# A change to a kernel

A Trainium2 kernel in raw Bass. Each change is traced through the code before it is run; then its result is given, and at the end why.

## The inputs

From the reference program:

~~~python
kernel_name = 'mk_xattn_ffn_d2_seqx_r4_5add20'
~~~

The reference program's inputs, by name, type and shape:

~~~text
x: float32 [4, 512, 256]
ctx_1024: float32 [4, 512, 256]
L0_xattn_W_diff: float32 [256, 256]
L0_xattn_b_diff: float32 [256]
L0_xattn_ln_g: float32 [256]
L0_xattn_ln_b: float32 [256]
L0_xattn_W1: float32 [1024, 256]
L0_xattn_b1: float32 [1024]
L0_xattn_W2: float32 [256, 1024]
L0_xattn_b2: float32 [256]
L0_ffn_W_in: float32 [256, 256]
L0_ffn_b_in: float32 [256]
L0_ffn_W_gate: float32 [256, 8]
L0_ffn_b_gate: float32 [8]
L0_ffn_W1: float32 [8, 256, 1024]
L0_ffn_b1: float32 [8, 1024]
L0_ffn_W2: float32 [8, 1024, 256]
L0_ffn_b2: float32 [8, 256]
L0_ffn_W_out: float32 [256, 256]
L0_ffn_b_out: float32 [256]
L1_xattn_Wq: float32 [256, 256]
L1_xattn_bq: float32 [256]
L1_xattn_Wk: float32 [256, 256]
L1_xattn_bk: float32 [256]
L1_xattn_Wv: float32 [256, 256]
L1_xattn_bv: float32 [256]
L1_xattn_Wo: float32 [256, 256]
L1_xattn_bo: float32 [256]
L1_ffn_w_red: float32 [256, 16]
L1_ffn_wg: float32 [8, 16]
L1_ffn_W1: float32 [8, 256, 512]
L1_ffn_b1: float32 [8, 512]
L1_ffn_W2: float32 [8, 512, 256]
L1_ffn_b2: float32 [8, 256]
~~~

## The kernel

This version passes the check below. Parts that the changes do not touch are left out, as marked.

~~~python
import numpy as np
import concourse.bass as bass
from concourse import mybir
from contextlib import ExitStack
from itertools import islice
F32 = mybir.dt.float32
F32R = mybir.dt.float32r
F16 = mybir.dt.float16
I32 = mybir.dt.int32
U32 = mybir.dt.uint32
ALU = mybir.AluOpType
ACT = mybir.ActivationFunctionType
AX = mybir.AxisListType
NB, TB, P, D = 4, 4, 128, 256
NT = NB * TB
S = 512
# ... lines 17 to 22 left out
WS = 64.0
K = 1024
# ... lines 25 to 30 stand in the diff
        self.eng, self.seen = eng, {}
    def wait_ge(self, sem, value):
        if value > self.seen.get(sem.name, 0):
            self.eng.wait_ge(sem, value)
            self.seen[sem.name] = value
class Steps:
    def __init__(self, sem):
        self.sem, self.n, self.last = sem, {}, None
# ... lines 39 to 42 left out
class Bank:
    def __init__(self, ap, full, out, use):
        self.ap, self.full, self.out = ap, full, out
        self.mm, self.ev, self.before = (full, use), (out, use), (out, use - 1)
class Ring:
# ... lines 48 to 50 left out
    def take(self):
        n, i = divmod(self.at, len(self.banks))
        self.at += 1
        return Bank(*self.banks[i], self.base[i] + n + 1)
    def skip(self, n):
        self.at += n
    def rest(self, w):
        assert self.at == self.total, (self.at, self.total)
        for i, (_, _, out) in enumerate(self.banks):
# ... lines 60 to 68 left out
    for _ in main:
# ... lines 70 to 74 left out
    for side, _ in sides:
        weave(side if drain else None)
def pause(n):
    for _ in range(n):
        yield
# ... lines 80 to 84 left out
class Zone:
    def __init__(self, nc, start, length):
        self.nc, self.start, self.end, self.at = nc, start, start + length, start
    def __call__(self, name, *shape, dt=F32):
        t = self.nc.alloc_sbuf_tensor_at(name, list(shape), dt, offset=self.at)
        n = 2 if dt == F16 else 4
        for s in shape[1:]:
            n *= s
        self.at += n + (-n) % 32
        assert self.at <= self.end, (name, shape, self.at - self.end)
        return t
def build(nc, a, out):
    ctx = ExitStack()
    with ctx:
        sems = {}
        def sem(name):
            if name not in sems:
                sems[name] = ctx.enter_context(nc.semaphore("s_" + name))
            return sems[name]
        b0 = nc.sbuf_base + (-nc.sbuf_base) % 64
        PZ = Zone(nc, b0, 40 * K)
        WA = Zone(nc, PZ.end, 20 * K)
        SZ = Zone(nc, WA.end, 19 * K)
        MZ = Zone(nc, SZ.end, 128 * K)
        assert MZ.end <= nc.sbuf_usable_end
        X = PZ("X", 128, NT, D)
        ident, identh = PZ("ident", 128, 128), PZ("identh", 128, 128, dt=F16)
# ... lines 112 to 128 left out
        WdT = WA("WdT", 128, 2, D)
# ... lines 130 to 135 left out
        LNZ = Zone(nc, SZ.start + 16 * K, 3 * K)
        lnx, lnq, lno = ([stats(LNZ, f"{k}{i}", 4) for i in range(2)] for k in "xqo")
        sums = [LNZ(f"sums{i}", 128, 8) for i in range(2)]
        rr8 = [LNZ(f"r{i}", 128, 24) for i in range(2)]
        rinv = [LNZ(f"rinv{i}", 128, 4) for i in range(2)]
        TZ = Zone(nc, LNZ.at, LNZ.end - LNZ.at)
        tv, trash = TZ("tv", 128, 2, NT), TZ("trash", 128, N0)
        prow, qrow, qmask = TZ("prow", 128, 8), TZ("qrow", 128, 4), TZ("qmask", 128, 2, E)
        gi0, di0, gi1, di1 = (TZ(n, 128, k) for n, k in (("gi0", N0), ("di0", N0), ("gi1", N1), ("di1", N1)))
        TQ, TC, LQ, LC = (MZ(n, 128, 4, D) for n in ("TQ", "TC", "LQ", "LC"))
# ... lines 146 to 154 stand in the diff
        Q = [MZ(f"Q{i}", 128, 4, D) for i in range(3)]
        HT = [MZ(f"HT{i}", 128, 2, 2, S, dt=F16) for i in range(2)]
        gt_at = MZ.at
        G32 = [MZ(f"G32_{i}", 128, S) for i in range(4)]
        GT = [MZ(f"GT{i}", 128, 2, S, dt=F16) for i in range(8)]
        FZ = Zone(nc, MZ.at, MZ.end - MZ.at)
        gz = Zone(nc, gt_at, 40 * K)
        KVC = [gz(f"KVC{i}", 128, 2, S) for i in range(2)]
# ... lines 163 to 166 left out
        SRS = [nc.alloc_sbuf_tensor_at(f"SRs{i}", [128, CH], F32, offset=o) for i, o in enumerate(stage)]
        lgz, top, idxu = FZ("lgz", 128, NT, E), FZ("top", 128, NT, 8), FZ("idxu", 128, NT, 8)
        lnm = [stats(FZ, f"m{i}", 4) for i in range(2)]
        XZ = Zone(nc, SZ.start, 16 * K)
# ... lines 171 to 174 left out
        SRW = [nc.alloc_sbuf_tensor_at(f"SRW{i}", [128, CH], F32, offset=WA.start + 4 * i * K) for i in range(3)]
# ... lines 176 to 249 left out
        BZ = Zone(nc, bc_off, 5 * K)
# ... lines 251 to 256 left out
        HZ1 = Zone(nc, MZ.start + 16 * K, 16 * K)
        HL1 = HZ1("HL1", 128, 4, 2 * D, dt=F16)
        R1 = Routing(1, 1, N1, HZ1, HZ1, tei1, gi1, di1)
        VA_off = MZ.start + 80 * K
        SR1 = [nc.alloc_sbuf_tensor_at(f"SR1_{i}", [128, CH], F32, offset=VA_off + 4 * K * i) for i in range(2)]
        SR2 = [nc.alloc_sbuf_tensor_at(f"SR2_{i}", [128, CH], F32, offset=VA_off + 4 * K * i) for i in range(4)]
        XT1 = nc.alloc_sbuf_tensor_at("XT1", [128, 2, S], F32, offset=QHL_off)
        XR1 = nc.alloc_sbuf_tensor_at("XR1", [16, S], F32, offset=MT_off)
        EZ1 = Split2(Zone(nc, WA.start, 18 * K), Zone(nc, SZ.start, 16 * K))
        b2m1 = EZ1("b2m1", 128, E * D)
        E1 = Experts(1, [[o, o + 8 * K] for o in (MZ.start + 32 * K, MZ.start + 48 * K)] + [[MZ.start + 64 * K, last_zone]], 4, N1, ACT.Gelu, b1m1, b2m1, tei1, EZ1)
        GB1 = [nc.alloc_sbuf_tensor_at(f"GB1_{i}", [128, 4, D], F32, offset=MZ.start + 4 * i * K) for i in range(NB)]
# ... lines 269 to 272 left out
        cv = a["ctx_1024"].rearrange("b (t p) d -> b p t d", p=128)
# ... lines 274 to 280 stand in the diff
            ring_of[name] = ids, [uses.get(BANK[i], 0) for i in ids], total
            for k, i in enumerate(ids):
# ... lines 283 to 302 left out
        splits = dict(a=(cut(*W1x, a["W1T"].rearrange("p c n -> p (c n)")) + cut(*W2x, a["W2T"].rearrange("p c n -> p (c n)")), SR0, turn(4, 3)),
# ... lines 304 to 307 left out
        for tag in "ampno":
            chunks, _, turns = splits[tag]
# ... lines 310 to 335 left out
        def order(p):
# ... lines 337 to 396 left out
            for _ in range(2):
# ... lines 398 to 406 left out
        def sync_program(sync):
# ... lines 408 to 410 left out
            def load(name, o, i):
                n[name] = n.get(name, 0) + 16
                return sync.dma_start(o, i).then_inc(sem("d_" + name), 16)
            def start():
# ... lines 415 to 420 stand in the diff
                    load("wp", bc[:, i, :], a[name].partition_broadcast(128))
            def kv_load(b):
                if b >= 2:
                    w.wait_ge(sem("d_vw"), 16 * (b - 1))
# ... lines 425 to 431 stand in the diff
            def loads2():
# ... lines 433 to 438 left out
                load("wb", ioj[:, :], a["ioj"])
# ... lines 440 to 451 stand in the diff
                chunks, ring, turns = splits[tag]
# ... lines 453 to 548 left out
            def attend(b, tails):
# ... lines 550 to 559 left out
                for n in range(32):
                    s2.extend([S2.take(), S2.take()])
                    yield
                    if n in (12, 20, 28):
                        M.skip(1)
                    yield
                tails[b] = tail() if b < NB - 1 else pause(24)
            def gate(b):
                yield from pause(GAP)
                for n in (GAP, GAP, GAP + 1):
                    M.skip(1)
                    yield from pause(n)
                M.skip(1)
                yield from pause(GAP + 1)
                for _ in range(2):
                    M.skip(1)
# ... lines 576 to 580 left out
            def finish():
                all_out(w, E1)
                for b in range(NB):
                    load(f"g{b}", GB1[b][:, :, :], E1.outs[b * S:b * S + S].rearrange("(t p) d -> p t d", p=128))
                for t in range(3, NT, 4):
# ... lines 586 to 592 stand in the diff
                       attend_done=attend_done, finish=finish))
        def tensor_program(pe):
# ... lines 595 to 601 stand in the diff
                for i, t in enumerate(tiles):
                    ins = pe.transpose(k.ap[0:t.shape[1], i * 128:(i + 1) * 128], t, ident[:, :])
                ins.then_inc(k.full, 1)
                return k
            def pre(b):
                yield from pause(12)
                for c in range(2):
                    w.wait_ge(sem("d_ident"), 16)
                    w.wait_ge(sem("dif"), b + 1)
                    transpose4(T, [TQ[:, t, c * 128:(c + 1) * 128] for t in range(4)])
                    yield
                for c in range(2):
                    w.wait_ge(sem("lgr"), b + 1)
                    lt[b] = transpose4(T, [LQ[:, t, c * 128:(c + 1) * 128] for t in range(4)])
                    yield
            def s_exp(b):
                w.wait_ge(*lt[b].ev)
                for mc in range(4):
                    k = Sx.take()
                    w.wait_ge(*k.before)
                    for c in range(2):
                        ins = pe.matmul(k.ap, LT[b % 2][:, c, mc * 128:(mc + 1) * 128], DT[b % 2][:, c, :], start=c == 0, stop=c == 1)
                    ins.then_inc(k.full, 1)
                    yield
# ... lines 626 to 658 stand in the diff
                yield
            def mlp(b):
# ... lines 661 to 663 left out
                for hc in range(8):
                    k = Sx.take()
                    w.wait_ge(*k.before)
                    seq = [(W1x[x], i, c) for x, i in ((0, 0), (1, 0), (0, 1)) for c in range(2)]
                    for n, (wt, i, c) in enumerate(seq):
                        off = c * H0 + hc * 128
                        ins = pe.matmul(k.ap, wt[:, off:off + 128], HT[b % 2][:, i, c, :], start=n == 0, stop=n == 5)
                    ins.then_inc(k.full, 1)
                    yield
                w.wait_ge(*lo_token("a"))
                for t in range(4):
                    k = Y.take()
                    w.wait_ge(*k.before)
                    for hc in range(8):
                        w.wait_ge(sem("g_lo"), 8 * b + hc + 1)
                        for n, (i, x) in enumerate(((0, 0), (0, 1), (1, 0))):
                            ins = pe.matmul(k.ap[:, 0:D], GT[hc][:, i, t * 128:(t + 1) * 128], W2x[x][:, hc * D:(hc + 1) * D],
                                            start=hc == 0 and n == 0, stop=hc == 7 and n == 2)
                    ins.then_inc(k.full, 1)
                    yield
                yield
            def project(r, src, wi, c):
                k = r.take()
                w.wait_ge(*k.before)
                for kk in range(2):
                    ins = pe.matmul(k.ap[:, 0:S], Wqkv[:, wi, kk, c * 128:(c + 1) * 128], src[:, kk, :], start=kk == 0, stop=kk == 1)
                ins.then_inc(k.full, 1)
            def kv(b):
                w.wait_ge(sem(f"d_ctt{b % 2}"), 16 * (b // 2 + 1))
                w.wait_ge(sem("d_wc"), 16)
# ... lines 694 to 699 stand in the diff
                    for kk in range(2):
                        ins = pe.matmul(k.ap[:, 0:D], KVC[b % 2][:, kk, t * 128:(t + 1) * 128], Wqkv[:, 2, kk, :], start=kk == 0, stop=kk == 1)
                    ins.then_inc(k.full, 1)
                    yield
            def moe_pre(b):
                yield from pause(MP)
                w.wait_ge(sem("d_wb"), 9 * 16)
                w.wait_ge(sem("xn"), b + 1)
                for c in range(2):
                    kx = transpose4(T, [XN[:, t, c * 128:(c + 1) * 128] for t in range(4)])
# ... lines 710 to 712 left out
                for t in range(4):
                    kh = Y.take()
                    w.wait_ge(*kh.before)
                    for c in range(2):
                        ins = pe.matmul(kh.ap[:, 0:D], xt[:, c, t * 128:(t + 1) * 128], Win[:, c, :], start=c == 0, stop=c == 1)
                    ins.then_inc(kh.full, 1)
# ... lines 719 to 721 left out
                for c in range(2):
                    kx = transpose4(T, [XN[:, t, c * 128:(c + 1) * 128] for t in range(4)])
# ... lines 724 to 726 left out
                w.wait_ge(*k.before)
# ... lines 728 to 730 left out
                ins.then_inc(k.full, 1)
# ... lines 732 to 737 left out
            def tables():
                k = Y.take()
                w.wait_ge(*k.before)
# ... lines 741 to 743 left out
                pe.matmul(k.ap[:, 128:136], U[:, :], ones[:, 0:8], start=True, stop=True).then_inc(k.full, 1)
            def ranks(r, b, y):
                k = y.take()
                w.wait_ge(*k.before)
# ... lines 748 to 757 left out
                pe.matmul(k.ap[:, 4 * E:5 * E], oh[:, :], r.Mc[:, :], start=False, stop=True).then_inc(k.full, 1)
            def place(r, b, y):
                k = y.take()
                w.wait_ge(*k.before)
# ... lines 762 to 765 left out
                ins.then_inc(k.full, 1)
                placed_at[r.L] = k.ev
            def route(r):
# ... lines 769 to 774 left out
                w.wait_ge(*k1.before)
                w.wait_ge(sem(f"sel{r.L}"), 1)
                pe.matmul(k1.ap[0:1, 0:r.n], oh[:, 0:1], r.le[:, :], start=True, stop=True).then_inc(k1.full, 1)
                w.wait_ge(*k2.before)
                w.wait_ge(*placed_at[r.L])
                pe.matmul(k2.ap[:, 0:r.n], r.V[:, :], r.sel[:, :], start=True, stop=True).then_inc(k2.full, 1)
            def experts(M):
# ... lines 782 to 785 left out
                def load(j):
                    k = eX.take()
                    w.wait_ge(*k.before)
                    w.wait_ge(sem("idh"), 1)
                    w.wait_ge(*tile_dma("x", L, j))
                    kh = k.ap.bitcast(F16).rearrange("p (c n) -> p c n", c=8)
                    for c in range(4):
                        ins = pe.transpose(kh[:, c, :], M.xr[j % 4][:, c * 128:(c + 1) * 128], identh[:, :])
                    ins.then_inc(k.full, 1)
                    return k
                def up(j):
# ... lines 797 to 799 left out
                    for hc in range(hc_n):
                        if hc % 4 == 0:
                            k = eU.take()
                            w.wait_ge(*k.before)
# ... lines 804 to 809 left out
                        if h4 == 3:
                            ins.then_inc(k.full, 1)
                        yield
                def down(j):
# ... lines 814 to 816 left out
                    w.wait_ge(*k.before)
                    for hc in range(hc_n):
# ... lines 819 to 823 left out
                        if hc == hc_n - 1:
                            ins.then_inc(k.full, 1)
# ... lines 826 to 843 left out
            def combine(b):
# ... lines 845 to 850 left out
                for t in range(4):
                    k = cY.take()
                    w.wait_ge(*k.before)
                    for c in range(2):
                        ins = pe.matmul(k.ap[:, 0:D], MT[b % 2][:, c, t * 128:(t + 1) * 128], Wout[:, c, :], start=c == 0, stop=c == 1)
                    ins.then_inc(k.full, 1)
# ... lines 857 to 869 left out
            def maxima(b, ahead=None):
                for half in range(2):
                    w.wait_ge(*q_loaded(b))
                    w.wait_ge(sem(f"d_ks{b % 2}{half}"), 96 * (b // 2 + 1))
                    for t in range(4):
                        for s in range(4 * half, 4 * half + 4):
                            k = psum_m.take()
                            w.wait_ge(*k.before)
# ... lines 878 to 880 left out
                            ins.then_inc(k.full, 1)
# ... lines 882 to 886 left out
            def attend(b, tails):
                box = {}
                def av(q):
                    g, kc = divmod(q, 4)
                    if kc == 0:
                        box["o"] = o.take()
                        w.wait_ge(*box["o"].before)
# ... lines 894 to 900 left out
                    ins.then_inc(box["o"].full if kc == 3 else sem("av"), 1)
                    if kc == 3:
                        box[g] = box["o"]
                def norm(g, r):
                    w.wait_ge(*box[g].ev)
                    k = r.take()
                    w.wait_ge(*k.before)
                    for t in range(4):
                        ins = pe.transpose(k.ap[:, t * 128:(t + 1) * 128], OS[g % 2][:, t * 128:(t + 1) * 128], ident[:, :])
                    ins.then_inc(k.full, 1)
                    return k
                w.wait_ge(sem(f"d_one{b % 2}"), 32)
                for n in range(32):
                    g, kc, s = n // 8, n % 8 // 2, n // 8 * 2 + n % 2
                    w.wait_ge(sem(f"d_qm{b % 2}{g // 2}"), 32 * (b // 2 + 1))
                    for j in range(2):
                        k = S2.take()
                        w.wait_ge(*k.before)
                        pe.matmul(k.ap, KS[b % 2][64 * j:64 * j + 49, s, kc * 128:(kc + 1) * 128], QS[b % 3][64 * j:64 * j + 49, s, :],
                                  start=True, stop=True).then_inc(k.full, 1)
# ... lines 921 to 929 left out
                def tail():
# ... lines 931 to 942 left out
                    for t in range(4):
                        k = r.take()
                        w.wait_ge(*k.before)
# ... lines 946 to 948 left out
                        ins.then_inc(k.full, 1)
# ... lines 950 to 952 left out
            def wg_norm():
                k = psum_m.take()
                w.wait_ge(*k.before)
                w.wait_ge(sem("wgn"), 1)
                pe.transpose(k.ap[0:16, 0:E], wgt[:, 32:48], ident[0:E, 0:E]).then_inc(k.full, 1)
            def gate(b):
# ... lines 959 to 965 left out
                w.wait_ge(*k.before)
                for c in range(2):
                    ins = pe.matmul(k.ap[0:16, 0:S], wred[:, c, :], XT1[:, c, :], start=c == 0, stop=c == 1)
                ins.then_inc(k.full, 1)
# ... lines 970 to 973 left out
                w.wait_ge(*k.before)
                for t in range(4):
                    ins = pe.matmul(k.ap[:, t * E:(t + 1) * E], XR1[:, t * 128:(t + 1) * 128], wgT[:, :], start=True, stop=True)
                ins.then_inc(k.full, 1)
# ... lines 978 to 983 left out
            order(dict(start=nop, kv_load=nop, loads1=nop, loads2=nop, pre=pre, s_exp=s_exp, rest=rest, mlp=mlp, kv=kv, split=skip_split,
# ... lines 985 to 987 left out
        def scalar_program(act):
            w = Waits(act)
            T, Sx, Y, psum_m = ring("T"), ring("S"), ring("Y"), ring("M")
# ... lines 991 to 993 left out
            def read_out(r, dst, f=ACT.Copy, view=lambda x: x, **kw):
                k = r.take()
                w.wait_ge(*k.mm)
                act.activation(dst, view(k.ap), f, **kw).then_inc(k.out, 1)
# ... lines 998 to 1007 stand in the diff
                ins.then_inc(sem("tanh"), 1)
# ... lines 1009 to 1011 left out
                for src, dst, o in ((TQ, LQ, 0), (TC, LC, 4)):
# ... lines 1013 to 1017 left out
                for c in range(2):
                    read_out(T, DT[i][:, c, :])
                    yield
                for c in range(2):
                    read_out(T, LT[i][:, c, :])
                    yield
            def s_exp(b):
                for mc in range(4):
# ... lines 1026 to 1040 stand in the diff
                if b == 0:
                    for c in range(2):
# ... lines 1043 to 1045 left out
                for hc in range(8):
                    k = Sx.take()
                    w.wait_ge(*k.mm)
# ... lines 1049 to 1057 left out
            def kv(b):
                w.wait_ge(sem("d_wp"), 8 * 16)
                for c in range(2):
                    k = Sx.take()
                    w.wait_ge(*k.mm)
                    w.wait_ge(sem(f"d_kw{c}"), 16 * b)
# ... lines 1064 to 1071 stand in the diff
                if tag == "p":
                    w.wait_ge(sem("x1"), NB)
                    w.wait_ge(*lo_token("m"))
                for i, (_, hi, _) in enumerate(chunks):
# ... lines 1076 to 1084 left out
            def moe_pre(b):
                yield from pause(MP)
                xt = XTH[:, :, :].rearrange("p a n -> p (a n)").rearrange("p (c n) -> p c n", c=2)
                for c in range(2):
                    read_out(T, xt[:, c, :])
# ... lines 1090 to 1118 left out
            def experts(M):
# ... lines 1120 to 1125 left out
                for j in range(M.n):
# ... lines 1127 to 1129 left out
                    for g in range(hc_n // 4):
                        x = j * (hc_n // 4) + g
                        k = eU.take()
                        w.wait_ge(*k.mm)
# ... lines 1134 to 1141 left out
            def combine(b):
                yield
                for t in range(4):
                    tt = 4 * b + t
                    w.wait_ge(sem(f"d_g{b}"), 32)
                    w.wait_ge(sem("ww"), 1)
                    act.activation(MO[b % 2][:, t, :], GB[b][:, t, 0, :], ACT.Copy, scale=ww[:, 0, tt:tt + 1]).then_inc(sem("mo_a"), 1)
# ... lines 1149 to 1154 left out
            def qprep(b):
# ... lines 1156 to 1166 left out
                for c in range(2):
                    k = psum_m.take()
                    w.wait_ge(*k.mm)
# ... lines 1170 to 1180 left out
            def attend(b, tails):
                for n in range(32):
# ... lines 1183 to 1185 left out
                    for i in range(2):
                        k = S2.take()
                        w.wait_ge(*k.mm)
# ... lines 1189 to 1212 left out
            def gate(b):
# ... lines 1214 to 1224 left out
                w.wait_ge(*k.mm)
# ... lines 1226 to 1237 left out
        def vector_program(v):
            w, c = Waits(v), Steps(sem)
            T, Sx, Y, psum_m = ring("T"), ring("S"), ring("Y"), ring("M")
            cY, R = ring("cY"), ring("R")
            def rsqrt(x, n, tmp, parts=128):
# ... lines 1243 to 1248 left out
                for _ in range(3):
# ... lines 1250 to 1255 left out
            def ln_stats(tiles, of, ready=None):
                st, mv, ve, tmp = of
                for i, t in enumerate(tiles):
# ... lines 1259 to 1271 left out
            def start():
# ... lines 1273 to 1279 stand in the diff
                v.memset(VAB[:, :, :, 16:32], 0.0).then_inc(*c.up("v"))
# ... lines 1281 to 1283 left out
            f_done = {}
            def pre(b):
# ... lines 1286 to 1293 left out
                w.wait_ge(sem("tanh"), b + 1)
                v.tensor_scalar(r[:, 0:8], sums[i][:, :], 0.499, 128.0 + 1e-8, ALU.mult, ALU.add).then_inc(*c.up("v"))
# ... lines 1296 to 1304 left out
                for src, o in ((TQ, 0), (TC, 4)):
# ... lines 1306 to 1309 left out
                v.tensor_tensor(TQ[:, :, :], TQ[:, :, :], TC[:, :, :], ALU.subtract).then_inc(*c.up("dif"))
                yield from pause(3)
                for _ in range(4):
                    T.take()
                    yield
            def s_exp(b):
                for mc in range(4):
                    Sx.take()
                    yield
            def rest(b):
                i, q, z = b % 2, Q[b % 3], UZ
                w.wait_ge(sem("qb"), b + 1)
                for t in range(4):
                    k = Y.take()
# ... lines 1324 to 1346 stand in the diff
                    v.tensor_scalar(z[:, :, cc * 128:(cc + 1) * 128], k.ap.rearrange("p (t n) -> p t n", t=4), pp[:, cc:cc + 1], pp[:, 2 + cc:3 + cc],
# ... lines 1348 to 1355 left out
            def mlp(b):
# ... lines 1357 to 1362 left out
                for t in range(4):
                    k = Y.take()
                    w.wait_ge(*k.mm)
                    v.scalar_tensor_tensor(out=q[:, t, :], in0=k.ap[:, 0:D], scalar=1.0 / WS, in1=q[:, t, :], op0=ALU.mult, op1=ALU.add).then_inc(k.out, 1)
                    o.append(k.ev)
# ... lines 1368 to 1378 left out
            def kv(b):
                for cc in range(2):
                    k = Sx.take()
                    w.wait_ge(sem("k_hi"), 2 * b + cc + 1)
                    w.wait_ge(sem(f"d_kw{cc}"), 16 * b)
# ... lines 1384 to 1389 stand in the diff
                    w.wait_ge(sem("d_vw"), 16 * b)
                    v.tensor_tensor(VAB[:, t, :, 0:16], k.ap[:, 0:D].rearrange("p (h d) -> p h d", d=16), bv.rearrange("p (h d) -> p h d", d=16),
                                    ALU.add).then_inc(k.out, 1)
                    yield
            def split(tag):
                chunks, bufs, turns = splits[tag]
                yield
                for i, (_, hi, lo) in enumerate(chunks):
# ... lines 1398 to 1403 left out
            def moe_pre(b):
# ... lines 1405 to 1410 left out
                T.skip(2)
                yield from pause(2)
                w.wait_ge(sem("d_wb"), 9 * 16)
                for t in range(4):
                    k = Y.take()
                    w.wait_ge(*k.mm)
# ... lines 1417 to 1419 left out
                T.skip(2)
                yield from pause(2)
                k = Y.take()
                w.wait_ge(*k.mm)
# ... lines 1424 to 1441 left out
            def tables():
# ... lines 1443 to 1446 left out
                w.wait_ge(*k.mm)
# ... lines 1448 to 1482 left out
            def place(r, b, y):
                k, ns, last = y.take(), r.ns, b == NB - 1
                ranks = k.ap[:, 0:4 * E].rearrange("p (t e) -> p t e", e=E)
                w.wait_ge(*k.mm)
# ... lines 1487 to 1528 left out
            def placed(r, b, y):
                k = y.take()
                w.wait_ge(*k.mm)
                if b == 0:
                    v.tensor_copy(r.V[:, :], k.ap[:, 0:128]).then_inc(k.out, 1)
                else:
                    w.wait_ge(*placed_at[r.L])
                    v.tensor_tensor(r.V[:, :], k.ap[:, 0:128], r.V[:, :], ALU.add).then_inc(k.out, 1)
                placed_at[r.L] = k.ev
            def route(r):
# ... lines 1539 to 1543 left out
                w.wait_ge(*k2.mm)
# ... lines 1545 to 1549 left out
                w.wait_ge(*k1.mm)
# ... lines 1551 to 1575 left out
            def experts(M):
# ... lines 1577 to 1579 left out
                def load(j):
                    k = eX.take()
                    w.wait_ge(*k.mm)
                    v.tensor_copy(M.xt[j % 2][:, :, :], k.ap.bitcast(F16)[:, 0:4 * TOK].rearrange("p (c n) -> p c n", c=4)).then_inc(k.out, 1)
# ... lines 1584 to 1592 left out
                def down(j):
# ... lines 1594 to 1599 left out
                    w.wait_ge(*k.mm)
# ... lines 1601 to 1626 left out
            def combine(b):
                yield
                for t in range(4):
                    tt = 4 * b + t
                    w.wait_ge(sem("mo_a"), tt + 1)
# ... lines 1632 to 1637 left out
                for t in range(4):
                    k = cY.take()
                    w.wait_ge(*k.mm)
# ... lines 1641 to 1644 left out
            x2_done, x3_done, placed_at = {}, {}, {}
# ... lines 1646 to 1664 left out
            def maxima(b, ahead=None):
                mx = MXB[b % 2]
                for half in range(2):
                    for t in range(4):
                        for s in range(4 * half, 4 * half + 4):
                            k = psum_m.take()
                            w.wait_ge(*k.mm)
# ... lines 1672 to 1675 left out
                    w.wait_ge(*k.mm)
# ... lines 1677 to 1679 left out
            def attend(b, tails):
                cxv = CX[:, :, :].rearrange("p a n -> p (a n)").rearrange("p (t h d) -> p t h d", t=4, h=NH)
                def norm(g, r):
                    k, rc = r.take(), RC[g % 2]
                    w.wait_ge(*k.mm)
# ... lines 1685 to 1694 left out
                def tail():
# ... lines 1696 to 1700 left out
                    for cc in range(2):
                        k = r.take()
                        if cc and b == NB - 1:
                            w.wait_ge(*k.mm)
# ... lines 1705 to 1707 left out
                    for t in range(4):
                        k = r.take()
                        w.wait_ge(*k.mm)
# ... lines 1711 to 1714 left out
            def wg_norm():
# ... lines 1716 to 1730 left out
                w.wait_ge(*k.mm)
                v.tensor_copy(wgT[:, :], k.ap[0:16, 0:E]).then_inc(k.out, 1)
            def gate(b):
# ... lines 1734 to 1748 left out
                w.wait_ge(*k.mm)
# ... lines 1750 to 1771 left out
            order(dict(start=start, kv_load=nop, loads1=nop, loads2=nop, pre=pre, s_exp=s_exp, rest=rest, mlp=mlp, kv=kv, split=split,
                       moe_pre=moe_pre, tables=tables, route=route, experts=experts,
                       combine_begin=combine_begin, combine=combine, clear=nop, norms=norms, qprep=qprep, load_half=nop,
                       load_v=lambda b: pause(1), maxima=maxima, attend_loads=nop, attend=attend, wg_norm=wg_norm, gate=gate,
                       attend_done=nop, finish=finish))
# ... lines 1777 to 1782 stand in the diff
                pool.tensor_tensor(LQ[:, :, :], LQ[:, :, :], LC[:, :, :], ALU.subtract).then_inc(sem("lgr"), 1)
                yield from pause(5)
# ... lines 1785 to 1790 stand in the diff
            def s_exp(b):
                for mc in range(4):
# ... lines 1793 to 1804 stand in the diff
                yield
# ... lines 1806 to 1812 left out
            def mlp(b):
# ... lines 1814 to 1817 left out
                for _ in range(4):
                    Y.skip(1)
                    yield
                yield
            def kv(b):
                for c in range(2):
                    k = Sx.take()
# ... lines 1825 to 1830 stand in the diff
                w.wait_ge(sem("va"), 1)
                w.wait_ge(*k.ev)
                pool.dma_start(vd[b], VAB[:, :, :, :]).then_inc(sem("d_vw"), 16)
            def moe_pre(b):
                yield from pause(MP + 2)
                for _ in range(2):
                    Y.skip(2)
                    yield
# ... lines 1839 to 1843 left out
                Y.skip(1)
                yield
                yield
                Y.skip(1)
                yield from pause(3)
                Y.skip(1)
                yield
            def experts(M):
                L, r = M.L, (R0, R1)[M.L]
                eX, eD = ring(f"eX{L}"), ring(f"eD{L}")
                def fetch(j):
                    if j >= 4:
                        w.wait_ge(*eX.take().mm)
# ... lines 1857 to 1968 left out
~~~

## The check

Each version is built for the chip and then run in the instruction-level simulator with its race detector on. The run must end, and the outputs must be finite and agree with the reference within bounds. A version can fail by a data race, a semaphore race, a deadlock, NaN or inf, wrong values, a read of memory that it has not written, or a refusal by the build. The simulator fills memory that was never written with NaN and refuses most reads of bytes that still belong to an earlier tile.

## Change 1, to the kernel above

~~~diff
--- before.py
+++ after.py
@@ -25,6 +25,7 @@
 CH = 1024
 GAP, MP, QR = 3, 5, 3
 LAG = 1, 2
+RP = 3
 BANK = {i: i for i in range(8)} | {"p0": 0, "p2": 2}
 class Waits:
     def __init__(self, eng):
@@ -146,9 +147,9 @@
         DT = [MZ(f"DT{i}", 128, 2, S) for i in range(2)]
         LT = [MZ(f"LT{i}", 128, 2, S) for i in range(2)]
         ET = [MZ(f"ET{i}", 128, 4, S) for i in range(2)]
-        CT = [MZ(f"CT{i}", 128, 4, D + 1) for i in range(2)]
-        UB = [MZ(f"UB{i}", 128, D) for i in range(2)]
-        UT = [MZ(f"UT{i}", 128, 2, 128) for i in range(2)]
+        CT = MZ("CT", 128, 4, D)
+        vz = Zone(nc, SZ.start, 16 * K)
+        VW = [z(f"VW{i}", 128, 4, D + 1) for i, z in enumerate((vz, vz, MZ, MZ))]
         UZ = MZ("UZ", 128, 4, D)
         XB = MZ("XB", 128, 4, D)
         stage = [MZ.at + 4 * K, MZ.at + 8 * K, MZ.at + 12 * K]
@@ -274,7 +275,7 @@
         ov = out.rearrange("b (t p) d -> p (b t) d", p=128)
         ring_of, uses = {}, {}
         for name, ids, total in (
-                ("T", [0, 1], 14 * NB), ("S", [2, 3, 4], 14 * NB), ("Y", [5, 6, 7], 23 * NB + 3),
+                ("T", [0, 1], 10 * NB), ("S", [2, 3, 4], 14 * NB), ("Y", [5, 6, 7], 23 * NB + 3),
                 ("eX0", [0, 1], N0), ("eU0", [2, 3, 4], 2 * N0), ("eD0", [5, 6, 7], N0), ("cT", [4, 5], 2 * NB), ("cY", [6, 7], 4 * NB),
                 ("M", ["p0", "p2"], (32 + 2 + 4 + 3 + 6) * NB + 7 * (NB - 1) + 1), ("S2", [4, 5, 6], 64 * NB), ("o", [7], 4 * NB), ("R", [4, 5, 6, 7], 7 + 2),
                 ("eX1", [0, 1], N1), ("eU1", [2, 3, 4], N1), ("eD1", [5, 6, 7], N1)):
@@ -415,6 +416,7 @@
                 load("ident", ident[:, :], a["ident"])
                 load("x0", X[:, 0:4, :], xv[0])
                 load("wc", Wqkv[:, 1:3, :, :], a["Wqkv"][:, 1:3])
+                load("wa", WdT[:, :, :], a["WdT"])
                 load("wp", pp[:, :], a["pp"])
                 for i, name in enumerate(["L0_xattn_ln_g", "L0_xattn_ln_b", "L0_xattn_b_diff", "L0_xattn_b2", "L0_ffn_b_out",
                                           "L1_xattn_bo", "L1_xattn_bv"]):
@@ -425,7 +427,6 @@
                 load(f"ctt{b % 2}", KVC[b % 2][:, :, :], a["ctxT"][b])
             def loads1():
                 load("x1", X[:, 4:8, :], xv[1])
-                load("wa", WdT[:, :, :], a["WdT"])
                 load("x2", X[:, 8:12, :], xv[2])
                 load("x3", X[:, 12:16, :], xv[3])
                 load("wd", Wqkv[:, ::3, :, :], a["Wqkv"][:, ::3])
@@ -440,12 +441,12 @@
                 load("wb", Wout[:, :, :], a["Wout"])
                 load("wb", b1m[:, :], a["b1m0"])
             def pre(b):
-                if b >= 2:
-                    w.wait_ge(sem("z"), b - 1)
-                load(f"c{b % 2}", CT[b % 2][:, :, 0:D], cv[b])
+                if b:
+                    w.wait_ge(sem("tanh"), b)
+                load("c", CT[:, :, :], cv[b])
                 yield from pause(16)
             def kv(b):
-                yield from pause(6)
+                yield from pause(10)
                 if b + 2 < NB:
                     kv_load(b + 2)
             def split(tag):
@@ -586,7 +587,7 @@
                     w.wait_ge(sem("x4"), t // 4 + 1)
                     load("out", ov[:, t - 3:t + 1, :], X[:, t - 3:t + 1, :])
                 w.wait_ge(sem("d_out"), n["out"])
-            order(dict(start=start, kv_load=kv_load, loads1=loads1, loads2=loads2, pre=pre, s_exp=lambda b: pause(4), rest=lambda b: pause(8),
+            order(dict(start=start, kv_load=kv_load, loads1=loads1, loads2=loads2, pre=pre, s_exp=lambda b: pause(4), rest=lambda b: pause(3 + RP),
                        mlp=lambda b: pause(13), kv=kv, split=split, moe_pre=lambda b: pause(17), tables=nop,
                        route=nop, experts=experts, combine_begin=nop, combine=combine, clear=clear, norms=nop, qprep=qprep, load_half=load_half,
                        load_v=load_v, maxima=maxima, attend_loads=attend_loads, attend=attend, wg_norm=lambda: M.skip(1), gate=gate,
@@ -595,7 +596,7 @@
             w = Waits(pe)
             T, Sx, Y, psum_m = ring("T"), ring("S"), ring("Y"), ring("M")
             o, cT, cY, S2, R = ring("o"), ring("cT"), ring("cY"), ring("S2"), ring("R")
-            et, lt, placed_at = {}, {}, {}
+            et, lt, placed_at, vw_done = {}, {}, {}, {}
             def transpose4(r, tiles):
                 k = r.take()
                 w.wait_ge(*k.before)
@@ -626,33 +627,17 @@
                 et[b] = k
             def rest(b):
                 w.wait_ge(*et[b].ev)
-                w.wait_ge(sem("d_wa"), 16)
-                w.wait_ge(sem("neg"), 2)
-                us = []
+                w.wait_ge(sem("neg"), 4)
+                w.wait_ge(*vw_done[b])
                 for t in range(4):
                     k = Y.take()
                     w.wait_ge(*k.before)
                     for mc in range(4):
-                        ins = pe.matmul(k.ap[:, 0:D + 1], ET[b % 2][:, mc, t * 128:(t + 1) * 128], CT[b % 2][:, mc, :], start=mc == 0, stop=mc == 3)
+                        ins = pe.matmul(k.ap[:, 0:D + 1], ET[b % 2][:, mc, t * 128:(t + 1) * 128], VW[b][:, mc, :], start=mc == 0, stop=mc == 3)
                     ins.then_inc(k.full, 1)
-                    us.append(k)
                     if t % 2 == 1:
                         yield
-                        for tt in (t - 1, t):
-                            kt = T.take()
-                            w.wait_ge(*kt.before)
-                            w.wait_ge(*us[tt].ev)
-                            for c in range(2):
-                                ins = pe.transpose(kt.ap[:, c * 128:(c + 1) * 128], UB[tt % 2][:, c * 128:(c + 1) * 128], ident[:, :])
-                            ins.then_inc(kt.full, 1)
-                            ky = Y.take()
-                            w.wait_ge(*ky.before)
-                            w.wait_ge(*kt.ev)
-                            for c in range(2):
-                                ins = pe.matmul(ky.ap[:, 0:D], UT[tt % 2][:, c, :], WdT[:, c, :], start=c == 0, stop=c == 1)
-                            ins.then_inc(ky.full, 1)
-                            yield
-                yield
+                yield from pause(RP)
                 w.wait_ge(sem("z"), b + 1)
                 for c in range(2):
                     transpose4(T, [UZ[:, t, c * 128:(c + 1) * 128] for t in range(4)])
@@ -694,6 +679,15 @@
                 for c in range(2):
                     project(Sx, KVC[b % 2], 1, c)
                     yield
+                w.wait_ge(sem("d_wa"), 16)
+                for t in range(4):
+                    k = Y.take()
+                    w.wait_ge(*k.before)
+                    for kk in range(2):
+                        ins = pe.matmul(k.ap[:, 0:D], KVC[b % 2][:, kk, t * 128:(t + 1) * 128], WdT[:, kk, :], start=kk == 0, stop=kk == 1)
+                    ins.then_inc(k.full, 1)
+                    yield
+                vw_done[b] = k.ev
                 for t in range(4):
                     k = Y.take()
                     w.wait_ge(*k.before)
@@ -998,10 +992,10 @@
             def pre(b):
                 i = b % 2
                 yield from pause(2)
-                w.wait_ge(sem(f"d_c{i}"), 16 * (b // 2 + 1))
+                w.wait_ge(sem("d_c"), 16 * (b + 1))
                 w.wait_ge(sem("dif"), b)
                 for t in range(4):
-                    act.activation(TC[:, t, :], CT[i][:, t, 0:D], ACT.Tanh, accum_out=sums[i][:, 4 + t:5 + t])
+                    act.activation(TC[:, t, :], CT[:, t, :], ACT.Tanh, accum_out=sums[i][:, 4 + t:5 + t])
                 w.wait_ge(sem("q"), b + 1)
                 for t in range(4):
                     ins = act.activation(TQ[:, t, :], Q[b % 3][:, t, :], ACT.Tanh, accum_out=sums[i][:, t:t + 1])
@@ -1026,15 +1020,8 @@
                     read_out(Sx, ET[b % 2][:, mc, :], ACT.Exp, scale=-1.0 / 16)
                     yield
             def rest(b):
-                for t in range(4):
-                    Y.take()
-                    if t % 2 == 1:
-                        yield
-                        for tt in (t - 1, t):
-                            read_out(T, UT[tt % 2][:, :, :], view=lambda x: x[:, 0:256].rearrange("p (c n) -> p c n", c=2))
-                            Y.take()
-                            yield
-                yield
+                Y.skip(4)
+                yield from pause(2 + RP)
                 T.skip(2)
                 yield
             def mlp(b):
@@ -1064,8 +1051,10 @@
                     act.activation(KHL[c][:, 0, :], k.ap, ACT.Identity, bias=pp[:, 14 + c:15 + c]).then_inc(sem("k_hi"), 1)
                     yield
                 for t in range(4):
-                    Y.take()
-                    yield
+                    read_out(Y, VW[b][:, t, 0:D], view=lambda x: x[:, 0:D])
+                    yield
+                Y.skip(4)
+                yield from pause(4)
             def split(tag):
                 chunks, bufs, turns = splits[tag]
                 yield
@@ -1273,7 +1262,7 @@
                 v.memset(ones[:, :], 1.0).then_inc(*c.up("ones"))
                 w.wait_ge(sem("d_ident"), 16)
                 v.tensor_copy(identh[:, :], ident[:, :]).then_inc(*c.up("idh"))
-                for x in CT:
+                for x in VW:
                     v.memset(x[:, :, D:D + 1], -1.0).then_inc(*c.up("neg"))
                 v.memset(oh[:, :], 1.0)
                 v.memset(R0.Mc[:, :], 0.0)
@@ -1324,23 +1313,17 @@
                     w.wait_ge(*k.mm)
                     v.reciprocal(rinv[i][:, t:t + 1], k.ap[:, D:D + 1]).then_inc(*c.up("v"))
                     w.wait_ge(*c.last)
-                    v.scalar_tensor_tensor(out=UB[t % 2][:, :], in0=k.ap[:, 0:D], scalar=rinv[i][:, t:t + 1], in1=CT[i][:, t, 0:D],
+                    v.scalar_tensor_tensor(out=q[:, t, :], in0=k.ap[:, 0:D], scalar=rinv[i][:, t:t + 1], in1=q[:, t, :],
                                            op0=ALU.mult, op1=ALU.add).then_inc(k.out, 1)
-                    if t % 2 == 1:
+                    f_done[t] = k.ev
+                    if t == 1:
                         yield
-                        for tt in (t - 1, t):
-                            T.take()
-                            ky = Y.take()
-                            w.wait_ge(*ky.mm)
-                            v.tensor_tensor(q[:, tt, :], ky.ap[:, 0:D], q[:, tt, :], ALU.add).then_inc(ky.out, 1)
-                            f_done[tt] = ky.ev
-                            yield
                 sc = ln_stats([q[:, t, :] for t in range(4)], lnq[i], [f_done[t] for t in range(4)])
                 w.wait_ge(sem("h_lo"), b)
                 for t in range(4):
                     ins = v.tensor_scalar(z[:, t, :], q[:, t, :], *sc[t], ALU.subtract, ALU.mult)
                 ins.then_inc(*c.up("z"))
-                yield
+                yield from pause(1 + RP)
                 for cc in range(2):
                     k = T.take()
                     w.wait_ge(*k.mm)
@@ -1384,6 +1367,8 @@
                     v.scalar_tensor_tensor(out=KHL[cc][:, 1, :], in0=k.ap, scalar=pp[:, 14 + cc:15 + cc], in1=KHL[cc][:, 0, :].bitcast(F32),
                                            op0=ALU.add, op1=ALU.subtract).then_inc(k.out, 1)
                     yield
+                Y.skip(4)
+                yield from pause(4)
                 for t in range(4):
                     k = Y.take()
                     w.wait_ge(*k.mm)
@@ -1777,6 +1762,7 @@
         def pool_program(pool):
             w = Waits(pool)
             Sx, Y = ring("S"), ring("Y")
+            vw_done = {}
             def pre(b):
                 yield from pause(9)
                 w.wait_ge(sem("ln"), b + 1)
@@ -1785,6 +1771,9 @@
                 q, x = Q[b % 3], X[:, 4 * b:4 * b + 4, :]
                 w.wait_ge(sem("d_wp"), 8 * 16)
                 w.wait_ge(sem("tanh"), b + 1)
+                w.wait_ge(*vw_done[b])
+                pool.tensor_tensor(q[:, :, :], q[:, :, :], VW[b][:, :, 0:D], ALU.add).then_inc(sem("qv"), 1)
+                w.wait_ge(sem("qv"), b + 1)
                 pool.tensor_tensor(q[:, :, :], q[:, :, :], bdiff.unsqueeze(1).to_broadcast([128, 4, D]), ALU.add).then_inc(sem("qb"), 1)
                 pool.tensor_tensor(x, x, lnb.unsqueeze(1).to_broadcast([128, 4, D]), ALU.add).then_inc(sem("xb"), 1)
                 yield from pause(2)
@@ -1793,12 +1782,8 @@
                     Sx.take()
                     yield
             def rest(b):
-                for _ in range(2):
-                    Y.skip(2)
-                    yield
-                    for _ in range(2):
-                        Y.skip(1)
-                        yield
+                Y.skip(4)
+                yield from pause(1 + RP)
                 q = Q[b % 3]
                 w.wait_ge(sem("z"), b + 1)
                 pool.tensor_tensor(q[:, :, :], q[:, :, :], b2a.unsqueeze(1).to_broadcast([128, 4, D]), ALU.add).then_inc(sem("fb"), 1)
@@ -1825,6 +1810,10 @@
                     w.wait_ge(*k.ev)
                     pool.dma_start(kd[b].rearrange("q p c n -> p q c n")[:, :, c, :], KHL[c][:, :, :].bitcast(F32)).then_inc(sem(f"d_kw{c}"), 16)
                     yield
+                for _ in range(4):
+                    k = Y.take()
+                    yield
+                vw_done[b] = k.ev
                 for _ in range(4):
                     k = Y.take()
                     yield
~~~

### Trace

1. The diff, hunk by hunk.
- `RP = 3` is a new pause length.
- `CT[2]`, `UB`, `UT` become one `CT` of [128,4,256] plus `VW[0..3]` of [128,4,257]. VW0 and VW1 sit at `SZ.start`, VW2 and VW3 in MZ.
- Ring T total goes from 14*NB to 10*NB.
- The `wa` load moves from `loads1` to `start`.
- Sync `pre` uses `d_c` and waits `tanh`. Sync `kv` pauses 10, and sync `rest` pauses 6.
- Tensor `rest` drops the T transposes and WdT matmuls. Tensor `kv` gains four Y groups and `vw_done`.
- Scalar: `pre` reads `CT`, `rest` skips, `kv` reads Y into VW.
- Vector: memsets -1 into four columns, `rest` updates `q` directly, `kv` skips four Y.
- Pool: `vw_done`, a new add of VW into `q`, and changed skips.

2. Space. Removed from MZ: 2*4128 (4112 padded to 32) + 2*1024 + 2*1024 = 12352 bytes. Added: 4096 + 2*4128 = 12352. `UZ`, `XB`, `stage`, `gt_at` and every later offset therefore stay where they were. VW0 and VW1 use 8256 of the 16384 bytes of `vz`, below LNZ at `SZ.start + 16K`.

3. Who else owns the first 16 KiB of SZ? `XZ = Zone(nc, SZ.start, 16 * K)` holds later buffers, and `EZ1` uses the zone for layer 1. Lines 130 to 135, 171 to 174 and `order` are left out, so neither the early owners nor the time of the first XZ write can be seen. No printed line shows an overlap in time between VW0 or VW1 and another writer. This remains the main uncertainty.

4. Ring T. Per batch: `pre` takes 4, `rest` takes 2, and `moe_pre` takes two groups of 2, which is 10. With NB=4 that is 40 and matches the new total. Vector `rest` has its two takes in `for cc in range(2)`; scalar has `T.skip(2)`.

5. Ring Y. Old `rest` used 8 and `kv` 4; new `rest` uses 4 and `kv` 8. The total 23*NB+3 holds. In `kv`, tensor takes 4 (VW) then 4 (V), scalar reads 4 then skips 4, vector skips 4 then takes 4, and pool takes 4 then 4. Within `kv` taken alone, all four count the same uses.

6. Do the yields keep the weave aligned? In `kv`: tensor 2+4+4=10, scalar 2+4+4=10, vector 2+4+4=10, pool 2+4+4=10, sync pause 10. In `rest`: tensor 2+3+1=6, sync 3+3=6, scalar 5+1=6. Vector has 1+4 plus its trailing yield, and pool 4 plus its trailing two. The old counts were 8 everywhere, which fixes those trailing yields at one and two. Scalar and pool now skip all 4 Y at the first step where tensor takes 2 and 2. That matters only if another Y user is woven between the two halves, and `order` is left out.

7. Is `vw_done[b]` set in Python before it is read? Tensor `rest(b)` and pool `pre(b)` after 14 pauses read it. `KVC` lies at `gt_at`, over `G32`, which `mlp` uses, and `start` loads `wc` and `wp` ahead of `loads1`. This points to `kv` running early. Even if `kv(b)` is woven with `pre(b)`, pool sets the entry after six yields, before its read. A missing entry cannot be shown.

8. VW written before read. `read_out(Y, VW[b][:, t, 0:D], ...)` waits `k.mm`, and `activation(...).then_inc(k.out, 1)` increments at completion. `vw_done[b] = k.ev` is the fourth group's eviction. The Trainium skill's PSUM page says the ScalarE queue is strict FIFO and that engine-attached increments fire on completion, so the fourth covers t=0..3. Column D comes from the vector memset; `neg` reaches 4 after four `c.up`, and tensor waits 4. The memset and scalar bytes are disjoint.

9. WdT. Tensor waits `d_wa` 16 before the new matmuls, and the load is now in `start`. KVC and WdT are both fp32. Output is 256 columns, 1 KiB, inside one 2 KiB bank; in `rest` 257 columns take 1028 bytes. ScalarE may read PSUM.

10. KVC reuse. `kv_load(2)` waits `d_vw` 16, set by pool's DMA after the last V eviction of `kv(0)`. The VW matmuls precede the V matmuls on TensorE, so they finished reading KVC[0]. The same holds for b=3 with 32.

11. Bank semaphores. Y `out` is now incremented by scalar for VW and by vector for V. Can two increments meet one wait? Use n+1's matmul waits `k.before` (out, n), and its eviction waits that matmul's `full`. Increments of one bank are chained across engines, and no wait can be met by a different one.

12. Single `CT`. Load b waits `tanh` >= b. The TC activations of batch b-1 precede the incrementing TQ activation on the FIFO scalar queue, so the reads are over. Vector `rest` and the matmuls of tensor `rest` no longer read CT, so dropping the `z` wait leaves no reader. `d_c` has one load in flight, so 16*(b+1) is a full count. The sync wait needs only `pre(b-1)`, whose loads were issued before.

13. `q` accesses. Pool waits `tanh` b+1, then adds VW, waits `qv` b+1 before the bias add, and the latter raises `qb`. The `qv` wait also satisfies the skill's warning on consecutive Pool instructions. Vector waits `qb` b+1 before its update. `f_done[t] = k.ev` goes to `ln_stats`. Pool's later add waits `z`. Both of vector's later readers stay ordered.

14. Lost waits. The removed block held UB and UT waits only, whose buffers are gone. `ET` is still released through the matmuls that vector's rest evictions follow.

15. Values. Column D gives -sum, and `rinv` is -1/sum. New `q` = q + VW - (E·VW)/sum, with VW = ctx·Wd. The old one was q + (ctx - E·ctx/sum)·Wd, the same by linearity. Token t*128+p is the row in both `cv` and the KVC slice, assuming `ctxT` is the transpose of `ctx_1024`.

16. Weighing: counts, bytes, banks and semaphores close. The riskiest new access is VW0/VW1 at `SZ.start`; printed lines order its write and reads by `vw_done` and `neg`, while aliasing rests on lines left out. A collision there would show as a race or as a refused read. The forecast is a pass.

Verdict before the run: it passes the check (chance of passing: 70 in 100).

### Result

The version passed the check.

## Why change 1 passed

A near version failed with a data race:

~~~text
RaceCondition: Single-core race (core 0)
WRITE(KVC0_153) without proper synchronization with prior op READ(KVC0_153) which is PE instruction #13, but this WRITE is only synchronized with PE instructions through #12. The current op is SDMA packets on HWDGE queue of SP (qSPDynamicHW) engines 0,1,2,3,4,5,6,7,8,9,10,11,12,13,14,15 (#31 on engine 0).
Prior Instruction I-9446 :  PE Matmult wait:S[s_ev_6]>=1 out=[dt.float32@pb3_set:[[1024, 128], [1, 256]]] in=[dt.float32@WdT_71_set:[[512, 128], [1, 256]], dt.float32@KVC0_153_set:[[1024, 128], [1, 128]]] start_tensor_calc=True stop_tensor_calc=False tile_size=(128, 128) tile_position=(0, 0) 
[cut]
~~~

From that version to this one (the hunks that bear on the fault; 3 others are left out):

~~~diff
--- before.py
+++ after.py
@@ -680,4 +680,13 @@
                     project(Sx, KVC[b % 2], 1, c)
                     yield
+                w.wait_ge(sem("d_wa"), 16)
+                for t in range(4):
+                    k = Y.take()
+                    w.wait_ge(*k.before)
+                    for kk in range(2):
+                        ins = pe.matmul(k.ap[:, 0:D], KVC[b % 2][:, kk, t * 128:(t + 1) * 128], WdT[:, kk, :], start=kk == 0, stop=kk == 1)
+                    ins.then_inc(k.full, 1)
+                    yield
+                vw_done[b] = k.ev
                 for t in range(4):
                     k = Y.take()
@@ -687,13 +696,4 @@
                     ins.then_inc(k.full, 1)
                     yield
-                w.wait_ge(sem("d_wa"), 16)
-                for t in range(4):
-                    k = Y.take()
-                    w.wait_ge(*k.before)
-                    for kk in range(2):
-                        ins = pe.matmul(k.ap[:, 0:D], KVC[b % 2][:, kk, t * 128:(t + 1) * 128], WdT[:, kk, :], start=kk == 0, stop=kk == 1)
-                    ins.then_inc(k.full, 1)
-                    yield
-                vw_done[b] = k.ev
             def moe_pre(b):
                 yield from pause(MP)
@@ -1814,11 +1814,11 @@
                     k = Y.take()
                     yield
+                vw_done[b] = k.ev
+                for _ in range(4):
+                    k = Y.take()
+                    yield
                 w.wait_ge(sem("va"), 1)
                 w.wait_ge(*k.ev)
                 pool.dma_start(vd[b], VAB[:, :, :, :]).then_inc(sem("d_vw"), 16)
-                for _ in range(4):
-                    k = Y.take()
-                    yield
-                vw_done[b] = k.ev
             def moe_pre(b):
                 yield from pause(MP + 2)
~~~

The riskiest place is the reuse of `KVC[b % 2]`. `kv_load(b)` for `b >= 2` waits only for `d_vw` at `16 * (b - 1)`. Pool's `vd[0]` DMA raises that semaphore after `w.wait_ge(*k.ev)` on the last V group.

The `d_vw` wait therefore covers only TensorE reads issued up to that V group. In this version the new `WdT` matmuls stand before the V matmuls. The Trainium skill's TensorE page says matmuls start and complete in program order, so the last V eviction also shows that the `WdT` matmuls have read `KVC`.

The near version issued the `WdT` group after V, and its pool sent the `vd[b]` DMA before taking the VW groups. `d_vw` then said nothing about those reads. The message matches: the SP queue writes `KVC0_153`, synchronised with PE only through #12, while #13 reads `WdT_71` and `KVC0_153`. The order of the `WdT` and V loops, with `k` in pool's `w.wait_ge(*k.ev)` naming the last V group of `kv(0)`, closes it.

The deciding rule, that a DMA may overwrite a buffer only after a semaphore covering another engine's last read of it, comes from the message and the code. On a chip the near version could load new context under a running matmul; that is likely harm, not run.

The trace in hindsight. The forecast was right. Step 10 decided it: `WdT` matmuls precede the V matmuls, and `d_vw` 16 and 32 guard the loads for b=2 and b=3. It left the completion-order rule uncited.

Step 14 is false: "The removed block held UB and UT waits only". The block also held the PSUM bank waits `w.wait_ge(*kt.before)` and `w.wait_ge(*ky.before)`; they went with their own takes.

Step 3 and the weave in step 6 rested on left-out lines, and the early `kv` order in step 7 was a guess. The pass settles in the simulator that `VW[0]` and `VW[1]` at `SZ.start` meet no unordered writer, and in the build that `vw_done[b]` exists when read.

To carry over. When a change adds a compute read of a double-buffered operand, find the semaphore that frees the buffer for reload and check that it covers the new read too, for instance because the read is issued on the same engine as, and before, a compute instruction that semaphore covers.
